# A change to a kernel

A Trainium2 kernel in raw Bass. Each change is traced through the code before it is run; then its result is given, and at the end why.

## The inputs

The reference program's inputs, by name, type and shape:

~~~text
x: float32 [8, 128, 256]
fside_S2_0: float32 [128]
ctx_2048: float32 [8, 128, 256]
L0_attn_Wq: float32 [256, 256]
L0_attn_bq: float32 [256]
L0_attn_Bq: float32 [16, 256]
L0_attn_Aq: float32 [256, 16]
L0_attn_Wk: float32 [256, 256]
L0_attn_bk: float32 [256]
L0_attn_Bk: float32 [16, 256]
L0_attn_Ak: float32 [256, 16]
L0_attn_Wv: float32 [256, 256]
L0_attn_bv: float32 [256]
L0_attn_Bv: float32 [16, 256]
L0_attn_Av: float32 [256, 16]
L0_attn_Wo: float32 [256, 256]
L0_attn_bo: float32 [256]
L0_attn_Bo: float32 [16, 256]
L0_attn_Ao: float32 [256, 16]
L0_xattn_k: float32 [16, 256]
L0_ffn_wg: float32 [256, 8]
L0_ffn_w1: float32 [8, 128, 256]
L0_ffn_w2: float32 [8, 256, 128]
~~~

## The kernel

This version passes the check below. Parts that the changes do not touch are left out, as marked.

~~~python
from contextlib import ExitStack
import concourse.bass as bass
from concourse import mybir
F32 = mybir.dt.float32
F32R = mybir.dt.float32r
I32 = mybir.dt.int32
ALU = mybir.AluOpType
ACT = mybir.ActivationFunctionType
AX = mybir.AxisListType
B = 8
S = 128
# ... lines 12 to 19 stand in the diff
NH = 16
CH = S // NH
E, TOP, HID = 8, 4, 128
EPS = 1e-5
NEWTON = 3
NEWTON_OPS = 1 + 4 * NEWTON
MATS = 4
Q, K, V, O = range(MATS)
# ... lines 28 to 32 left out
HID_BUFS = 4
ROOT_AT = 4, 6, 7
WARM = 13
AHEAD = 2
# ... lines 37 to 43 stand in the diff
            return stack.enter_context(nc.sbuf_tensor(name, shape, dt))
        def sem(name):
            return stack.enter_context(nc.semaphore(name))
        x_sb = sb("x_sb", [S, B, D])
        xT_sb = sb("xT_sb", [128, 2, C, S])
        ctx_r = sb("ctx_r", [S, B, D])
        ctx_c = sb("ctx_c", [128, B, C, S])
        w_sb = sb("w_sb", [128, MATS, C, D])
# ... lines 52 to 54 left out
        bqk_sb = sb("bqk_sb", [128, 2, C])
        bvo_sb = sb("bvo_sb", [128, 2, D])
# ... lines 57 to 59 left out
        ffn_hi = sb("ffn_hi", [128, FFN_W], F32R)
        ffn_lo = sb("ffn_lo", [128, FFN_W], F32R)
        wg_sb = sb("wg_sb", [128, C, E])
# ... lines 63 to 82 stand in the diff
        x2 = x_sb
        stats = sb("stats", [S, HB, 6])
        moments = sb("moments", [S, HB, 2])
# ... lines 86 to 93 left out
        vT = sb("vT", [128, B, C, S])
        skip_ctx = sb("skip_ctx", [S, B, D])
# ... lines 96 to 102 stand in the diff
        above = sb("above", [S, B, E * E])
        ties = sb("ties", [S, B, E * E])
        rank = sb("rank", [S, B, E])
        chosen = sb("chosen", [S, B, E])
        top = sb("top", [S, B])
# ... lines 108 to 119 stand in the diff
        ps_hidden, ps_expert = bank[3:5], [*bank[0:3], bank[5]]
        ps_gates = ps_expert[3], ps_turn[0]
        ld_w, ld_lora, ld_small, ld_const = [sem("ld_wqk"), sem("ld_wvo")], sem("ld_lora"), sem("ld_small"), sem("ld_const")
        ld_x, ld_ctx_rows, ld_ctx_cols = sem("ld_x"), sem("ld_ctx_rows"), sem("ld_ctx_cols")
        ld_wg, ld_ffn = sem("ld_wg"), sem("ld_ffn")
        ld_xT = [sem("ld_xT0"), sem("ld_xT1")]
        ld_toep = [sem(f"ld_toep{i}") for i in range(TOEP_SLOTS)]
        stored = sem("stored")
        lora_done, w_ready, cleared, xb_ready = sem("lora_done"), sem("w_ready"), sem("cleared"), sem("xb_ready")
# ... lines 129 to 138 stand in the diff
        offset_mult, offset_ready, offset_here = sem("offset_mult"), sem("offset_ready"), sem("offset_here")
        rooted = sem("rooted")
        vT_done, vT_ready, gated_ready, blocks_done, direct_ready, base_ready = (
            sem("vT_done"), sem("vT_ready"), sem("gated_ready"), sem("blocks_done"), sem("direct_ready"),
            sem("base_ready"))
        kv_ready, conv_done, z_ready, mixT_ready = sem("kv_ready"), sem("conv_done"), sem("z_ready"), sem("mixT_ready")
        mix_done, x2_summed, x2_ready = sem("mix_done"), sem("x2_summed"), sem("x2_ready")
# ... lines 146 to 148 left out
        w_hi_ready, w_lo_ready, x2T_split, h_split, skip_ready = (
# ... lines 150 to 160 left out
        def _(sp):
# ... lines 162 to 164 left out
            sp.dma_start(xT_sb[:, 0], xT[0]).then_inc(ld_xT[0], 16)
            sp.dma_start(w_sb[:, V:], WT[:, V:]).then_inc(ld_w[1], 16)
            sp.dma_start(xT_sb[:, 1], xT[1]).then_inc(ld_xT[1], 16)
            sp.dma_start(ctx_r[:], ctx_rows.rearrange("b s d -> s b d")).then_inc(ld_ctx_rows, 16)
            sp.dma_start(x_sb[:], x.rearrange("b s d -> s b d")).then_inc(ld_x, 16)
            sp.dma_start(ctx_c[:], ctx_cols).then_inc(ld_ctx_cols, 16)
            for u in range(TOEP_SLOTS):
# ... lines 172 to 182 stand in the diff
                with sp.Fori(TOEP_SLOTS if n == 0 else 0, NH - TOEP_SLOTS + 1, TOEP_SLOTS) as i:
                    for u in range(TOEP_SLOTS):
                        sp.wait_ge(conv_done, NH * n + i + u - TOEP_SLOTS + 1)
                        sp.dma_start(toep_sb[:, u], toep[bass.ds(i + u, 1)].rearrange("o p k m -> (o p) k m")
                                     ).then_inc(ld_toep[u], 16)
            with sp.Fori(0, B) as b:
                sp.wait_ge(final_ready, b + 1)
                sp.dma_start(out[bass.ds(b, 1)].rearrange("o s d -> (o s) d"),
                             final[:, bass.ds(b, 1), :].rearrange("s o d -> s (o d)")).then_inc(stored, 16)
            sp.wait_ge(stored, 16 * B)
        @block.scalar
        def _(act):
            act.dma_start(const_sb[:], consts).then_inc(ld_const, 16)
# ... lines 196 to 259 stand in the diff
            vT_out(B - 1)
            for part in range(W_PARTS // 2 + 1, W_PARTS):
                weights_hi(part, 1)
            def x2_norm(n):
                act.wait_ge(offset_ready if n == 0 else offset_here, 1)
                for q in range(HB):
                    nc.scalar.activation(x2[:, HB * n + q], x2[:, HB * n + q], ACT.Identity, bias=offset[:, q:q + 1],
                                         scale=rstd[:, q:q + 1]).then_inc(x2_ready, 1)
# ... lines 268 to 303 left out
        def _(pool):
            nc.gpsimd.memset(vz[:], 0.0).then_inc(cleared, 1)
# ... lines 306 to 318 stand in the diff
                if 0 in steps:
                    pool.wait_ge(guessed, call + 1)
                    nc.gpsimd.tensor_tensor(hv, v, minus_half[:, 0:n], ALU.mult).then_inc(newton, 1)
                for k in steps:
                    at = done + 1 + 4 * k
                    pool.wait_ge(newton, at)
                    nc.gpsimd.tensor_tensor(a, y, y, ALU.mult).then_inc(newton, 1)
                    pool.wait_ge(newton, at + 1)
                    nc.gpsimd.tensor_tensor(a, a, hv, ALU.mult).then_inc(newton, 1)
                    pool.wait_ge(newton, at + 2)
                    nc.gpsimd.tensor_tensor(a, a, three_halves[:, 0:n], ALU.add).then_inc(newton, 1)
                    pool.wait_ge(newton, at + 3)
                    nc.gpsimd.tensor_tensor(y, y, a, ALU.mult).then_inc(newton, 1)
            def row_offset(call):
                pool.wait_ge(newton, NEWTON_OPS * (call + 1))
                nc.gpsimd.tensor_tensor(offset[:], moments[:, :, 0], rstd[:], ALU.mult).then_inc(offset_mult, 1)
                pool.wait_ge(offset_mult, 1)
# ... lines 336 to 344 stand in the diff
                    pool.wait_ge(conv_done, k - CONV_BUFS + 1)
                shape = [128, HB * C, CH, CH]
                at = lambda t: t[:, half(n), :, bass.ds(CH * h, CH)].rearrange("p b c i -> p (b c) i")
                nc.gpsimd.tensor_tensor(
# ... lines 349 to 407 stand in the diff
            with pool.Fori(8, NH - 3, CONV_BUFS) as i:
                for u in range(CONV_BUFS):
                    products(0, i + u, u)
            base(B - 1, 1)
            pool.wait_ge(vT_ready, B)
            with pool.Fori(0, NH // CONV_BUFS - 1) as i:
# ... lines 414 to 421 left out
            def split_x2T(pair):
                pool.wait_ge(x2T_ready, 4 * (pair // 2) + 3 + pair % 2)
                at = lambda t: t[:, :, 2 * S * pair:2 * S * (pair + 1)]
# ... lines 425 to 450 left out
        def _(dve):
            def row(t, b):
                return t[:, bass.ds(b, 1), :].rearrange("p o d -> p (o d)")
            def statistics(rows, here=False, at=0):
                n = len(rows)
                cols = slice(at, at + n)
                dve.drain()
                for u, r in enumerate(rows):
                    nc.vector.bn_stats(stats[:, at + u], r)
                dve.drain()
                for u in range(n):
                    nc.vector.bn_aggr(moments[:, at + u], stats[:, at + u])
                dve.drain()
                v, y = nw_v[:, cols], rstd[:, cols]
                nc.vector.tensor_scalar(v, moments[:, cols, 1], EPS, None, ALU.add)
                if here:
                    nc.vector.tensor_scalar(nw_h[:, cols], moments[:, cols, 1], EPS, -0.5, ALU.add, ALU.mult)
                dve.drain()
                first_guess = nc.vector.tensor_scalar(y.bitcast(I32), v.bitcast(I32), -0.5, float(0x5F3759DF), ALU.mult,
                                                      ALU.add)
                if not here:
                    first_guess.then_inc(guessed, 1)
# ... lines 473 to 486 left out
            def layernorm(call, rows, outs, ready, at=0):
                if call is not None:
                    dve.wait_ge(newton, NEWTON_OPS * (call + 1))
                for u, (r, o) in enumerate(zip(rows, outs)):
                    nc.vector.tensor_scalar(o, r, moments[:, at + u, 0:1], rstd[:, at + u:at + u + 1], ALU.subtract,
                                            ALU.mult).then_inc(ready, 1)
            nc.vector.memset(warm[:], 0.0).then_inc(warm_ready, 1)
            def add_lora(m):
                dve.wait_ge(ld_w[m // 2], 16)
                dve.wait_ge(lora_done, m + 1)
                nc.vector.scalar_tensor_tensor(
                    out=w_sb[:, m].rearrange("p c d -> p (c d)"), in0=ps_lora[m][:], scalar=LORA,
                    in1=w_sb[:, m].rearrange("p c d -> p (c d)"), op0=ALU.mult, op1=ALU.add).then_inc(w_ready, 1)
            def v_out(b, slot):
                dve.wait_ge(v_done, b + 1)
                for e in range(2):
# ... lines 503 to 526 stand in the diff
            def direct_out(b):
# ... lines 528 to 569 stand in the diff
                    dve.wait_ge(mixT_ready, k - 1)
                nc.vector.tensor_tensor(
                    z[:, par % 2].rearrange("p (m i j) -> p m i j", i=CH, j=CH),
                    ps_conv[par][:].rearrange("p (m i j) -> p m i j", i=CH, j=CH),
                    ctx_c[:, half(n), :, bass.ds(CH * h, CH)].rearrange("p b c i -> p (b c) i").unsqueeze(3)
                    .to_broadcast([128, HB * C, CH, CH]), ALU.mult).then_inc(z_ready, 1)
            def gather(n, h, k, par):
                dve.wait_ge(z_ready, k + 1)
                nc.vector.tensor_reduce(
                    mixT[:, half(n), :, bass.ds(CH * h, CH)].rearrange("p b c i -> p (b c) i"),
                    z[:, par % 2].rearrange("p (m i j) -> p m j i", i=CH, j=CH), AX.X, ALU.add).then_inc(mixT_ready, 1)
            def two_heads(n, h, u):
                k = NH * n + h
                first = isinstance(k, int) and k == 0
                query(n, h, k, u, first)
# ... lines 585 to 599 stand in the diff
            with dve.Fori(2 * CONV_BUFS, NH - 3, CONV_BUFS) as i:
                two_heads(0, i, 0)
                two_heads(0, i + 2, 2)
            def x2_sum(pair):
                dve.wait_ge(mix_done, pair + 1)
                for b in (2 * pair, 2 * pair + 1):
                    dve.wait_ge(base_ready, b + 1)
# ... lines 607 to 718 left out
        def _(pe):
            mm = nc.tensor.matmul
            turn_block = nc.tensor.transpose
            pe.wait_ge(warm_ready, 1)
            for _ in range(WARM):
                mm(bank[0][:, 0:S], warm[:], warm[:], start=True, stop=True)
            pe.wait_ge(ld_lora, 32)
            def lora(m):
                for c in range(C):
# ... lines 728 to 787 stand in the diff
                last.then_inc(vT_done, 1)
            def convolve(k, slot, first=False):
                pe.wait_ge(ld_toep[slot], 4 * (k - slot) + 16)
                pe.wait_ge(kv_ready, k + 1)
                if not first:
                    pe.wait_ge(z_ready, k - CONV_BUFS + 1)
                near, far = toep_sb[:, slot, 0], toep_sb[:, slot, 1]
                chunk = lambda t, c: t.rearrange("p (b c n) -> p b c n", b=HB, c=C)[:, :, c]
                mm(ps_conv[slot][:], near, kv[:, slot], start=True, stop=False)
                mm(chunk(ps_conv[slot][:], 1), far, chunk(kv[:, slot], 0), start=False, stop=True).then_inc(conv_done, 1)
# ... lines 798 to 862 stand in the diff
                    convolve(i + u, u)
            def turn_mix(pair):
                for b in (2 * pair, 2 * pair + 1):
                    for c in range(C):
                        at = (b % 2) * D + c * 128
                        last = turn_block(ps_turn[b // 2 % 2][:, at:at + 128], mixT[:, b, c], ident)
                last.then_inc(mix_done, 1)
            def turn_x2(n):
                for b in range(HB * n, HB * n + HB):
                    pe.wait_ge(x2_ready, b + 1)
                    for c in range(C):
                        at = (b % 2) * D + c * 128
# ... lines 875 to 903 left out
            def hidden(p, e, first=False):
# ... lines 905 to 909 left out
                for c in range(C):
                    at = lambda t: t[:, c, bass.ds(2 * S * p, 2 * S)]
# ... lines 912 to 914 left out
            def expert(p, e, first=False):
# ... lines 916 to 919 left out
                for u in range(2):
                    at = lambda t: t[:, e % HID_BUFS, u * S:(u + 1) * S]
# ... lines 922 to 957 left out
def kernel(**inputs):
# ... lines 959 to 966 left out
    padded = np.zeros((NH, 128 + D), k.dtype)
    padded[:, 128:] = k
    m, l = np.arange(128)[:, None], np.arange(128)[None, :]
    toep = np.stack([padded[:, 128 + 128 * part + l - m] for part in range(2)], axis=2)
    consts = np.zeros((128, CONSTS), np.float32)
# ... lines 972 to 980 stand in the diff
        "x": x,
        "xT": x.reshape(B, S, C, 128).transpose(0, 3, 2, 1),
# ... lines 983 to 1004 left out
~~~

## The check

Each version is built for the chip and then run in the instruction-level simulator with its race detector on. The run must end, and the outputs must be finite and agree with the reference within bounds. A version can fail by a data race, a semaphore race, a deadlock, NaN or inf, wrong values, a read of memory that it has not written, or a refusal by the build. The simulator fills memory that was never written with NaN and refuses most reads of bytes that still belong to an earlier tile.

## Change 1, to the kernel above

~~~diff
--- before.py
+++ after.py
@@ -12,8 +12,9 @@
 D = 256
 C = D // 128
 HEADS, HD = 16, 16
-GROUPS = 4
-GH = HEADS // GROUPS
+GH = 4
+TILES = 2
+CHUNKS = B * C
 RANK = 16
 LORA = 8.0 / RANK
 SCALE = HD ** -0.5
@@ -37,7 +38,7 @@
 FFN_W = C * E * HID + E * D
 W_PARTS = 8
 W_PART = FFN_W // W_PARTS
-IDENT, BLOCK, HMASK, TRI, CONSTS = 0, 128, 256, 264, 328
+IDENT, BLOCK, HMASK, TRI, CONSTS = 0, 128, 256, 260, 324
 def program(nc, x, xT, ctx_rows, ctx_cols, WT, loraB, loraA, bqk, bvo, skip_bias, toep, ffnT, wgT, consts, out):
     with ExitStack() as stack:
         def sb(name, shape, dt=F32):
@@ -63,20 +64,21 @@
         const_sb = sb("const_sb", [128, CONSTS])
         ident = const_sb[:, IDENT:IDENT + 128]
         block_ones = const_sb[:, BLOCK:BLOCK + 128]
-        head_mask = const_sb[:, HMASK:HMASK + 8].rearrange("p (e w) -> p e w", e=2)
+        head_mask = const_sb[:, HMASK:HMASK + GH]
         earlier = const_sb[:, TRI:TRI + E * E]
         warm = sb("warm", [128, S])
         warmed = sb("warmed", [128, 1])
         qT = sb("qT", [128, 2, C, S])
         kT = sb("kT", [128, 2, C, S])
-        kM = sb("kM", [128, 2, C, 2, GH, S])
+        kM = sb("kM", [128, 2, C, GH, S])
         vz = sb("vz", [S, 2, C, 2, GH, 2 * HD])
-        rowmax = sb("rowmax", [S, 2, GH])
-        bound = sb("bound", [S, 2, GH])
-        prob_sum = sb("prob_sum", [S, 2, GH])
-        inv_sum = sb("inv_sum", [S, 2, GH])
-        probs = sb("probs", [S, 2, GH * S])
-        probsT = sb("probsT", [S, 2, GH * S])
+        bq_scaled = sb("bq_scaled", [128, C])
+        bound = sb("bound", [S, C, TILES, GH])
+        prob_sum = sb("prob_sum", [S, 2, C, TILES, GH])
+        inv_sum = sb("inv_sum", [S, HEADS])
+        probs = sb("probs", [S, C, TILES, GH * S])
+        probsT = sb("probsT", [S, C, HEADS // C, S])
+        invT = sb("invT", [128, D])
         attnT = sb("attnT", [128, C, S])
         x1 = sb("x1", [S, B, D])
         x1_now = sb("x1_now", [S, 2, D])
@@ -96,7 +98,7 @@
         gated = direct = skip_ctx
         z = sb("z", [128, 2, HB * C * CH * CH])
         mixT = vT
-        x2T = kM[:, 0].rearrange("p c e w s -> p c (e w s)")
+        x2T = kM[:].rearrange("p u c w s -> p u (c w s)")
         x2T_hi = sb("x2T_hi", [128, C, B * S], F32R)
         x2T_lo = sb("x2T_lo", [128, C, B * S], F32R)
         gate = sb("gate", [S, B, E])
@@ -108,12 +110,12 @@
         soft = sb("soft", [S, B, E])
         total = sb("total", [S, B])
         weight = sb("weight", [S, B, E])
-        hT = probs.rearrange("p e (f s) -> p (e f) s", f=2)
+        hT = probs[:, 0].rearrange("p e (f s) -> p (e f) s", f=2)
         hT_hi = sb("hT_hi", [HID, HID_BUFS, 2 * S], F32R)
         hT_lo = sb("hT_lo", [HID, HID_BUFS, 2 * S], F32R)
         final = x1
         bank = [stack.enter_context(nc.psum_tensor(f"bank{i}", [128, 512], F32)) for i in range(8)]
-        ps_scores, ps_turned = bank[0:2], bank[2:4]
+        ps_heads = [bank[0:2], bank[2:4]]
         ps_attn, ps_qk, ps_v, ps_o = bank[4], bank[5], bank[6], bank[7]
         ps_lora = bank[4:8]
         ps_conv, ps_turn = [bank[5], *bank[0:3]], bank[6:8]
@@ -129,10 +131,10 @@
         warm_ready = sem("warm_ready")
         qk_done, v_done, qk_ready, v_ready, kM_ready = (
             sem("qk_done"), sem("v_done"), sem("qk_ready"), sem("v_ready"), sem("kM_ready"))
-        scores_done, max_ready, bound_ready, probs_ready, inv_ready, scaled_ready, turned_done, probsT_ready = (
-            sem("scores_done"), sem("max_ready"), sem("bound_ready"), sem("probs_ready"), sem("inv_ready"),
-            sem("scaled_ready"), sem("turned_done"),
-            sem("probsT_ready"))
+        scores_done, bound_ready, probs_ready, turned_done, probsT_ready, bq_ready = (
+            sem("scores_done"), sem("bound_ready"), sem("probs_ready"), sem("turned_done"), sem("probsT_ready"),
+            sem("bq_ready"))
+        inv_ready, inv_turned, invT_ready = sem("inv_ready"), sem("inv_turned"), sem("invT_ready")
         pv_done, attnT_ready, o_done = sem("pv_done"), sem("attnT_ready"), sem("o_done")
         x1_summed, x1_ready = sem("x1_summed"), sem("x1_ready")
         guessed, newton = sem("guessed"), sem("newton")
@@ -172,11 +174,9 @@
                 sp.dma_start(toep_sb[:, u], toep[u]).then_inc(ld_toep[u], 16)
             sp.dma_start(wg_sb[:], wgT).then_inc(ld_wg, 16)
             sp.dma_start(ffn_sb[:], ffnT[:, 0:FFN_W // 2]).then_inc(ld_ffn, 16)
-            with sp.Fori(2, B - 1, 2) as i:
-                for slot in range(2):
-                    sp.wait_ge(v_done, i + slot - 1)
-                    sp.dma_start(xT_sb[:, slot], xT[bass.ds(i + slot, 1)].rearrange("o p c s -> (o p) c s")
-                                 ).then_inc(ld_xT[slot], 16)
+            for b in range(2, B):
+                sp.wait_ge(v_done, b - 1)
+                sp.dma_start(xT_sb[:, b % 2], xT[b]).then_inc(ld_xT[b % 2], 16)
             sp.wait_ge(w_lo_ready, W_PARTS // 2)
             sp.dma_start(ffn_sb[:], ffnT[:, FFN_W // 2:]).then_inc(ld_ffn, 16)
             for n in range(HALVES):
@@ -196,64 +196,69 @@
             act.dma_start(bqk_sb[:], bqk).then_inc(ld_small, 16)
             act.dma_start(bvo_sb[:], bvo.partition_broadcast(128)).then_inc(ld_small, 16)
             act.dma_start(skip_sb[:], skip_bias).then_inc(ld_small, 16)
-            def qk_out(b, slot):
-                act.wait_ge(qk_done, b + 1)
-                for c in range(C):
-                    for m, buf in ((Q, qT), (K, kT)):
-                        nc.scalar.activation(buf[:, slot, c], ps_qk[:, (2 * c + m) * S:(2 * c + m + 1) * S],
-                                             ACT.Identity, bias=bqk_sb[:, m, c:c + 1]).then_inc(qk_ready, 1)
-            def exp(G, par, first=False):
-                act.wait_ge(bound_ready, G + 1)
-                if not first:
-                    act.wait_ge(turned_done, G - 1)
-                for w in range(GH):
-                    ins = nc.scalar.activation(probs[:, par, w * S:(w + 1) * S], ps_scores[par][:, w * S:(w + 1) * S],
-                                               ACT.Exp, bias=bound[:, par, w:w + 1], scale=SCALE,
-                                               accum_out=prob_sum[:, par, w:w + 1])
+            def qk_out(m):
+                b, c = m // C, m % C
+                ps = ps_attn if m == 1 else ps_qk
+                at = c if m > 1 else 0
+                act.wait_ge(qk_done, m + 1)
+                nc.scalar.activation(qT[:, b % 2, c], ps[:, 2 * at * S:(2 * at + 1) * S], ACT.Identity,
+                                     bias=bq_scaled[:, c:c + 1], scale=SCALE).then_inc(qk_ready, 1)
+                nc.scalar.activation(kT[:, b % 2, c], ps[:, (2 * at + 1) * S:(2 * at + 2) * S], ACT.Identity,
+                                     bias=bqk_sb[:, K, c:c + 1]).then_inc(qk_ready, 1)
+            def exp(n, t):
+                b, c = n // C, n % C
+                act.wait_ge(bound_ready, 2 * n + t + 1)
+                for r in range(GH):
+                    ins = nc.scalar.activation(probs[:, c, t, r * S:(r + 1) * S], ps_heads[c][t][:, r * S:(r + 1) * S],
+                                               ACT.Exp, bias=bound[:, c, t, r:r + 1],
+                                               accum_out=prob_sum[:, b % 2, c, t, r:r + 1])
                 ins.then_inc(probs_ready, 1)
-            def turned_out(G, par, first=False):
-                act.wait_ge(turned_done, G + 1)
-                if not first:
-                    act.wait_ge(pv_done, G - 1)
-                nc.scalar.copy(probsT[:, par], ps_turned[par][:]).then_inc(probsT_ready, 1)
+            def turned_out(n, t):
+                c = n % C
+                act.wait_ge(turned_done, 2 * n + t + 1)
+                if n >= C:
+                    act.wait_ge(pv_done, n - C + 1)
+                nc.scalar.copy(probsT[:, c, GH * t:GH * (t + 1)].rearrange("p r s -> p (r s)"), ps_heads[c][t][:]
+                               ).then_inc(probsT_ready, 1)
+            def inv_out(b):
+                act.wait_ge(inv_turned, b + 1)
+                nc.scalar.copy(invT[:], ps_attn[:, D:2 * D]).then_inc(invT_ready, 1)
             def vT_out(b):
                 act.wait_ge(vT_done, b + 1)
-                nc.scalar.copy(vT[:, bass.ds(b, 1)].rearrange("p o c s -> p (o c s)"), ps_v[:, D:2 * D]
-                               ).then_inc(vT_ready, 1)
+                nc.scalar.copy(vT[:, b].rearrange("p c s -> p (c s)"), ps_v[:, D:2 * D]).then_inc(vT_ready, 1)
             def weights_hi(part, second):
                 nc.scalar.copy(ffn_hi[:, bass.ds(W_PART * part, W_PART)],
                                ffn_sb[:, bass.ds(W_PART * (part - W_PARTS // 2 * second), W_PART)]).then_inc(w_hi_ready, 1)
-            def step(b, slot, before=2, last=False, part=None):
-                for g in range(GROUPS):
-                    G = GROUPS * b + g
-                    if not last or g < GROUPS - 1:
-                        exp(G + 1, (g + 1) % 2, before == 0 and g == 0)
-                    if g == 0 and not last:
-                        if before:
-                            act.wait_ge(scores_done, GROUPS * b)
-                            act.wait_ge(kM_ready, 4 * b)
-                        qk_out(b + 1, 1 - slot)
-                    if g == GROUPS - 1 and before == 2:
-                        vT_out(b - 2)
-                    turned_out(G, g % 2, before == 0 and g < 2)
-                    if g == 2 and part is not None:
-                        weights_hi(part, 0)
             act.wait_ge(warm_ready, 1)
             nc.scalar.activation(warmed[:], warm[:, 0:1], ACT.Exp)
             act.wait_ge(ld_small, 48)
-            qk_out(0, 0)
+            act.wait_ge(bq_ready, 1)
+            qk_out(0)
+            qk_out(1)
             act.wait_ge(ld_ctx_rows, 16)
             nc.scalar.activation(skip_ctx[:].rearrange("p b d -> p (b d)"), ctx_r[:].rearrange("p b d -> p (b d)"),
                                  ACT.Copy, scale=skip_sb[:, 0:1]).then_inc(skip_ready, 1)
-            exp(0, 0, True)
-            step(0, 0, before=0)
-            step(1, 1, before=1)
-            act.wait_ge(ld_ffn, 16)
-            with act.Fori(2, B - 3, 2) as i:
-                step(i, 0, part=i - 2)
-                step(i + 1, 1, part=i - 1)
-            step(B - 2, 0)
-            step(B - 1, 1, last=True)
+            for n in range(CHUNKS):
+                b, c = n // C, n % C
+                exp(n, 0)
+                if n > 0:
+                    turned_out(n - 1, 1)
+                if n + 2 < CHUNKS:
+                    qk_out(n + 2)
+                if c == 0 and b >= 4:
+                    vT_out(b - 4)
+                exp(n, 1)
+                turned_out(n, 0)
+                if c == 0 and b >= 1:
+                    inv_out(b - 1)
+                if c == 1 and 2 <= b < 2 + W_PARTS // 2:
+                    if b == 2:
+                        act.wait_ge(ld_ffn, 16)
+                    weights_hi(b - 2, 0)
+            turned_out(CHUNKS - 1, 1)
+            inv_out(B - 1)
+            vT_out(B - 4)
+            vT_out(B - 3)
             vT_out(B - 2)
             act.wait_ge(ld_ffn, 32)
             weights_hi(W_PARTS // 2, 1)
@@ -306,13 +311,14 @@
             nc.gpsimd.memset(minus_half[:], -0.5).then_inc(cleared, 1)
             nc.gpsimd.memset(three_halves[:], 1.5).then_inc(cleared, 1)
             nc.gpsimd.memset(minus_one[:], -1.0).then_inc(cleared, 1)
-            def mask_keys(b, slot):
-                for c in range(C):
-                    pool.wait_ge(qk_ready, 4 * b + 2 * c + 2)
-                    for e in range(2):
-                        nc.gpsimd.tensor_tensor(
-                            kM[:, slot, c, e], kT[:, slot, c].unsqueeze(1).to_broadcast([128, GH, S]),
-                            head_mask[:, e].unsqueeze(2).to_broadcast([128, GH, S]), ALU.mult).then_inc(kM_ready, 1)
+            def mask_keys(m):
+                b, c = m // C, m % C
+                pool.wait_ge(qk_ready, 2 * m + 2)
+                if m >= 2 * C:
+                    pool.wait_ge(scores_done, 2 * (m - 2 * C) + 2)
+                nc.gpsimd.tensor_tensor(
+                    kM[:, b % 2, c], kT[:, b % 2, c].unsqueeze(1).to_broadcast([128, GH, S]),
+                    head_mask.unsqueeze(2).to_broadcast([128, GH, S]), ALU.mult).then_inc(kM_ready, 1)
             def inverse_root(call, n, steps=range(NEWTON)):
                 done = NEWTON_OPS * call
                 v, hv, a, y = nw_v[:, 0:n], nw_h[:, 0:n], nw_a[:, 0:n], rstd[:, 0:n]
@@ -336,9 +342,7 @@
                 nc.gpsimd.tensor_tensor(offset[:], offset[:], minus_one[:], ALU.mult).then_inc(offset_ready, 1)
             def base(b, slot):
                 pool.wait_ge(direct_ready, b + 1)
-                row = x1[:, bass.ds(b, 1), :].rearrange("p o d -> p (o d)")
-                nc.gpsimd.tensor_tensor(row, x1_now[:, slot], direct[:, bass.ds(b, 1), :].rearrange("p o d -> p (o d)"),
-                                        ALU.add).then_inc(base_ready, 1)
+                nc.gpsimd.tensor_tensor(x1[:, b], x1_now[:, slot], direct[:, b], ALU.add).then_inc(base_ready, 1)
             def products(n, h, slot, first=False):
                 k = NH * n + h
                 if not first:
@@ -349,59 +353,54 @@
                     kv[:, slot].rearrange("p (m i j) -> p m i j", i=CH, j=CH), at(vT).unsqueeze(3).to_broadcast(shape),
                     at(ctx_c).unsqueeze(2).to_broadcast(shape), ALU.mult).then_inc(kv_ready, 1)
             pool.wait_ge(ld_const, 16)
-            mask_keys(0, 0)
-            mask_keys(1, 1)
+            mask_keys(0)
+            mask_keys(1)
             def with_bias(b):
-                one = x_sb[:, bass.ds(b, 1), :].rearrange("p o d -> p (o d)")
-                nc.gpsimd.tensor_tensor(one, one, bvo_sb[:, 1], ALU.add).then_inc(xb_ready, 1)
+                nc.gpsimd.tensor_tensor(x_sb[:, b], x_sb[:, b], bvo_sb[:, 1], ALU.add).then_inc(xb_ready, 1)
             def gate_direct(b, slot):
                 pool.wait_ge(x1_ready, b + 1)
-                nc.gpsimd.tensor_tensor(gated[:, bass.ds(b, 1), :].rearrange("p o d -> p (o d)"), x1_now[:, slot],
-                                        skip_ctx[:, bass.ds(b, 1), :].rearrange("p o d -> p (o d)"), ALU.mult
-                                        ).then_inc(gated_ready, 1)
+                nc.gpsimd.tensor_tensor(gated[:, b], x1_now[:, slot], skip_ctx[:, b], ALU.mult).then_inc(gated_ready, 1)
             def weights_lo(part, second):
                 pool.wait_ge(w_hi_ready, part + 1)
                 cut = bass.ds(W_PART * part, W_PART)
                 whole = ffn_sb[:, bass.ds(W_PART * (part - W_PARTS // 2 * second), W_PART)]
                 nc.gpsimd.tensor_tensor(ffn_lo[:, cut], whole, ffn_hi[:, cut].bitcast(F32), ALU.subtract
                                         ).then_inc(w_lo_ready, 1)
-            pool.wait_ge(ld_x, 16)
-            pool.wait_ge(ld_small, 48)
-            with_bias(0)
             pool.wait_ge(cleared, CLEARED)
-            def step(b, slot, before=2, last=False, part=None, root=True):
-                if not last:
-                    pool.wait_ge(scores_done, GROUPS * b)
-                    mask_keys(b + 1, 1 - slot)
-                if before == 2:
-                    gate_direct(b - 2, slot)
-                with_bias(b)
-                if part is not None:
-                    weights_lo(part, 0)
-                if before == 2:
-                    base(b - 2, slot)
-                if root:
-                    inverse_root(b - 1, 1)
-            step(1, 1, before=1)
-            pool.wait_ge(skip_ready, 1)
-            with pool.Fori(2, B - 3, 2) as i:
-                step(i, 0, part=i - 2)
-                step(i + 1, 1, part=i - 1)
-            step(B - 2, 0, root=False)
+            for n in range(CHUNKS):
+                b, c = n // C, n % C
+                if n + 2 < CHUNKS:
+                    mask_keys(n + 2)
+                if n == 0:
+                    pool.wait_ge(ld_x, 16)
+                    pool.wait_ge(ld_small, 48)
+                if c == 0:
+                    with_bias(b)
+                    if b == 3:
+                        pool.wait_ge(skip_ready, 1)
+                    if b >= 3:
+                        gate_direct(b - 3, (b - 3) % 2)
+                    if 3 <= b < 3 + W_PARTS // 2:
+                        weights_lo(b - 3, 0)
+                elif b >= 2:
+                    inverse_root(b - 2, 1)
+                    if b >= 4:
+                        base(b - 4, b % 2)
             pool.wait_ge(ld_ctx_cols, 16)
             pool.wait_ge(vT_ready, HB)
             products(0, 0, 0, True)
             products(0, 1, 1, True)
-            inverse_root(B - 3, 1)
+            gate_direct(B - 3, 1)
             products(0, 2, 2, True)
+            inverse_root(B - 2, 1)
             products(0, 3, 3, True)
-            step(B - 1, 1, last=True)
+            base(B - 4, 0)
             products(0, 4, 0)
             gate_direct(B - 2, 0)
             products(0, 5, 1)
-            inverse_root(B - 1, 1, (0,))
+            base(B - 3, 1)
+            inverse_root(B - 1, 1)
             products(0, 6, 2)
-            inverse_root(B - 1, 1, range(1, NEWTON))
             products(0, 7, 3)
             base(B - 2, 0)
             gate_direct(B - 1, 1)
@@ -503,24 +502,24 @@
                     cut = lambda t: t.rearrange("p (c w e d) -> p c w e d", c=C, w=GH, e=2)[:, :, :, e, :]
                     nc.vector.tensor_tensor(vz[:, slot, :, e, :, HD * e:HD * (e + 1)], cut(ps_v[:, 0:D]),
                                             cut(bvo_sb[:, 0]), ALU.add).then_inc(v_ready, 1)
-            def row_bound(G, par, first=False):
-                dve.wait_ge(scores_done, G + 1)
-                nc.vector.tensor_reduce(rowmax[:, par], ps_scores[par][:].rearrange("p (h k) -> p h k", h=GH), AX.X,
-                                        ALU.max).then_inc(max_ready, 1)
-                if not first:
-                    dve.wait_ge(probs_ready, G - 1)
-                dve.wait_ge(max_ready, G + 1)
-                nc.vector.tensor_scalar(bound[:, par], rowmax[:, par], -SCALE, None, ALU.mult).then_inc(bound_ready, 1)
-            def scale(G, par):
-                dve.wait_ge(probs_ready, G + 1)
-                nc.vector.reciprocal(inv_sum[:, par], prob_sum[:, par]).then_inc(inv_ready, 1)
-                dve.wait_ge(inv_ready, G + 1)
-                heads = probs[:, par].rearrange("p (h k) -> p h k", h=GH)
-                nc.vector.tensor_tensor(heads, heads, inv_sum[:, par].unsqueeze(2).to_broadcast([S, GH, S]), ALU.mult
-                                        ).then_inc(scaled_ready, 1)
+            def row_bound(n, t):
+                c = n % C
+                dve.wait_ge(scores_done, 2 * n + t + 1)
+                if n >= C:
+                    dve.wait_ge(probs_ready, 2 * (n - C) + t + 1)
+                nc.vector.tensor_reduce(bound[:, c, t], ps_heads[c][t][:].rearrange("p (h k) -> p h k", h=GH), AX.X,
+                                        ALU.max, negate=True).then_inc(bound_ready, 1)
+            def inverse(b):
+                dve.wait_ge(probs_ready, 2 * C * (b + 1))
+                nc.vector.reciprocal(inv_sum[:], prob_sum[:, b % 2].rearrange("p c t r -> p (c t r)")
+                                     ).then_inc(inv_ready, 1)
             def attn_out(b):
-                dve.wait_ge(pv_done, GROUPS * b + GROUPS)
-                nc.vector.tensor_copy(attnT[:].rearrange("p c s -> p (c s)"), ps_attn[:, 0:D]).then_inc(attnT_ready, 1)
+                dve.wait_ge(pv_done, C * b + C)
+                dve.wait_ge(invT_ready, b + 1)
+                if b > 0:
+                    dve.wait_ge(o_done, b)
+                nc.vector.tensor_tensor(attnT[:].rearrange("p c s -> p (c s)"), ps_attn[:, 0:D], invT[:], ALU.mult
+                                        ).then_inc(attnT_ready, 1)
             def residual(b):
                 dve.wait_ge(o_done, b + 1)
                 nc.vector.tensor_tensor(row(x1, b), ps_o[:, 0:D], row(x_sb, b), ALU.add).then_inc(x1_summed, 1)
@@ -528,42 +527,40 @@
                 dve.wait_ge(blocks_done, b + 1)
                 nc.vector.tensor_tensor(row(direct, b), ps_o[:, D:2 * D], row(ctx_r, b), ALU.mult
                                         ).then_inc(direct_ready, 1)
-            def step(b, slot, before=2, last=False):
-                for g in range(GROUPS):
-                    G = GROUPS * b + g
-                    scale(G, g % 2)
-                    if g < 2 or not last:
-                        row_bound(G + 2, g % 2)
-                    if g == 0 and before:
-                        attn_out(b - 1)
-                    if g == 1 and not last:
-                        v_out(b + 1, 1 - slot)
-                    if g == 2 and before:
-                        dve.wait_ge(xb_ready, b)
-                        residual(b - 1)
-                    if g == 2 and before == 2:
-                        layernorm(b - 2, [row(x1, b - 2)], [x1_now[:, slot]], x1_ready)
-                    if g == 3 and before == 2:
-                        direct_out(b - 2)
-                    if g == 3 and before:
-                        statistics([row(x1, b - 1)])
+            dve.wait_ge(ld_small, 48)
+            nc.vector.tensor_scalar(bq_scaled[:], bqk_sb[:, Q], SCALE, None, ALU.mult).then_inc(bq_ready, 1)
             for m in (Q, K, V):
                 add_lora(m)
-            row_bound(0, 0, True)
-            row_bound(1, 1, True)
+            for n in range(C):
+                for t in range(TILES):
+                    row_bound(n, t)
             add_lora(O)
-            dve.wait_ge(ld_small, 48)
             dve.wait_ge(cleared, CLEARED)
             v_out(0, 0)
-            step(0, 0, before=0)
-            step(1, 1, before=1)
-            dve.wait_ge(ld_ctx_rows, 16)
+            for n in range(CHUNKS):
+                b, c = n // C, n % C
+                if 0 < n < CHUNKS - 1:
+                    for t in range(TILES):
+                        row_bound(n + 1, t)
+                if c == 0:
+                    if b >= 3:
+                        layernorm(b - 3, [x1[:, b - 3]], [x1_now[:, (b - 3) % 2]], x1_ready)
+                    if b >= 2:
+                        dve.wait_ge(xb_ready, b - 1)
+                        residual(b - 2)
+                    if b >= 1:
+                        attn_out(b - 1)
+                    if b >= 2:
+                        statistics([x1[:, b - 2]])
+                else:
+                    if b + 1 < B:
+                        v_out(b + 1, (b + 1) % 2)
+                    inverse(b)
+                    if b == 4:
+                        dve.wait_ge(ld_ctx_rows, 16)
+                    if b >= 4:
+                        direct_out(b - 4)
             dve.wait_ge(ld_ctx_cols, 16)
-            with dve.Fori(2, B - 3, 2) as i:
-                step(i, 0)
-                step(i + 1, 1)
-            step(B - 2, 0)
-            step(B - 1, 1, last=True)
             def query(n, h, k, par, first=False):
                 dve.wait_ge(conv_done, k + 1)
                 if not first:
@@ -585,15 +582,20 @@
                 query(n, h + 1, k + 1, u + 1, first)
                 gather(n, h, k, u)
                 gather(n, h + 1, k + 1, u + 1)
+            layernorm(B - 3, [x1[:, B - 3]], [x1_now[:, 1]], x1_ready)
+            dve.wait_ge(xb_ready, B)
+            residual(B - 2)
             attn_out(B - 1)
+            statistics([x1[:, B - 2]])
             two_heads(0, 0, 0)
+            direct_out(B - 4)
             layernorm(B - 2, [x1[:, B - 2]], [x1_now[:, 0]], x1_ready)
-            dve.wait_ge(xb_ready, B)
             residual(B - 1)
             statistics([x1[:, B - 1]])
             two_heads(0, 2, 2)
+            direct_out(B - 3)
+            two_heads(0, 4, 0)
             direct_out(B - 2)
-            two_heads(0, 4, 0)
             layernorm(B - 1, [x1[:, B - 1]], [x1_now[:, 1]], x1_ready)
             two_heads(0, 6, 2)
             direct_out(B - 1)
@@ -728,60 +730,78 @@
                     last = mm(ps_lora[m][:, c * D:(c + 1) * D], loraB_sb[:, m, c * 128:(c + 1) * 128], loraA_sb[:, m],
                               start=True, stop=True)
                 last.then_inc(lora_done, 1)
-            def project_qk(b, slot, first=False):
-                pe.wait_ge(ld_xT[slot], 8 * (b - slot) + 16)
-                if not first:
-                    pe.wait_ge(qk_ready, 4 * b)
+            def project_qk(m):
+                b, c = m // C, m % C
+                ps = ps_attn if m == 1 else ps_qk
+                at = c if m > 1 else 0
+                pe.wait_ge(ld_xT[b % 2], 16 * (b // 2) + 16)
+                if m >= 2:
+                    pe.wait_ge(qk_ready, 2 * m - 2)
+                if m >= 2 * C:
+                    pe.wait_ge(kM_ready, m - 2 * C + 1)
+                for mat in (Q, K):
+                    for d in range(C):
+                        last = mm(ps[:, (2 * at + mat) * S:(2 * at + mat + 1) * S], w_sb[:, mat, d, c * 128:(c + 1) * 128],
+                                  xT_sb[:, b % 2, d], start=(d == 0), stop=(d == C - 1))
+                last.then_inc(qk_done, 1)
+            def project_v(b):
+                if b > 0:
+                    pe.wait_ge(v_ready, 2 * b)
+                if b >= 5:
+                    pe.wait_ge(vT_ready, b - 4)
+                for d in range(C):
+                    last = mm(ps_v[:, 0:D], xT_sb[:, b % 2, d], w_sb[:, V, d], start=(d == 0), stop=(d == C - 1))
+                last.then_inc(v_done, 1)
+            def scores(n):
+                b, c = n // C, n % C
+                pe.wait_ge(qk_ready, 2 * n + 1)
+                pe.wait_ge(kM_ready, n + 1)
+                if n >= C:
+                    pe.wait_ge(probsT_ready, 2 * (n - C) + 2)
+                for t in range(TILES):
+                    rows = slice(64 * t, 64 * t + 64)
+                    mm(ps_heads[c][t][:], qT[rows, b % 2, c], kM[rows, b % 2, c].rearrange("p w s -> p (w s)"), start=True,
+                       stop=True).then_inc(scores_done, 1)
+            def turn(n, t):
+                c = n % C
+                pe.wait_ge(probs_ready, 2 * n + t + 1)
+                for r in range(GH):
+                    last = turn_block(ps_heads[c][t][:, r * S:(r + 1) * S], probs[:, c, t, r * S:(r + 1) * S], ident)
+                last.then_inc(turned_done, 1)
+            def weigh(n):
+                b, c = n // C, n % C
+                pe.wait_ge(probsT_ready, 2 * n + 2)
+                if c == 0:
+                    pe.wait_ge(v_ready, 2 * b + 2)
+                    if b > 0:
+                        pe.wait_ge(attnT_ready, b)
+                for e in range(2):
+                    for w in range(GH):
+                        last = mm(ps_attn[32 * w:32 * w + 32, c * S:(c + 1) * S], vz[:, b % 2, c, e, w],
+                                  probsT[:, c, 2 * w + e], start=(c == 0 and e == 0), stop=(e == 1),
+                                  skip_group_check=True)
+                last.then_inc(pv_done, 1)
+            def turn_inverse(b):
+                pe.wait_ge(inv_ready, b + 1)
                 for c in range(C):
-                    for m in (Q, K):
-                        at = 2 * c + m
-                        for d in range(C):
-                            last = mm(ps_qk[:, at * S:(at + 1) * S], w_sb[:, m, d, c * 128:(c + 1) * 128],
-                                      xT_sb[:, slot, d], start=(d == 0), stop=(d == C - 1))
-                last.then_inc(qk_done, 1)
-            def project_v(b, slot, first=False):
-                if not first:
-                    pe.wait_ge(v_ready, 2 * b)
-                for d in range(C):
-                    last = mm(ps_v[:, 0:D], xT_sb[:, slot, d], w_sb[:, V, d], start=(d == 0), stop=(d == C - 1))
-                last.then_inc(v_done, 1)
-            def scores(b, g, slot, first=False):
-                c, e = g // 2, g % 2
-                if e == 0:
-                    pe.wait_ge(qk_ready, 4 * b + 2 * c + 1)
-                pe.wait_ge(kM_ready, 4 * b + 2 * c + e + 1)
-                if not first:
-                    pe.wait_ge(probs_ready, GROUPS * b + g - 1)
-                mm(ps_scores[e][:], qT[:, slot, c], kM[:, slot, c, e].rearrange("p w s -> p (w s)"), start=True,
-                   stop=True).then_inc(scores_done, 1)
-            def turn(G, par, first=False):
-                pe.wait_ge(scaled_ready, G + 1)
-                if not first:
-                    pe.wait_ge(probsT_ready, G - 1)
-                for n in range(GH):
-                    last = turn_block(ps_turned[par][:, n * S:(n + 1) * S], probs[:, par, n * S:(n + 1) * S], ident)
-                last.then_inc(turned_done, 1)
-            def weigh(b, g, slot, first=False):
-                c, e = g // 2, g % 2
-                G = GROUPS * b + g
-                pe.wait_ge(probsT_ready, G + 1)
-                if g == 0:
-                    pe.wait_ge(v_ready, 2 * b + 2)
-                    if not first:
-                        pe.wait_ge(attnT_ready, b)
-                for w in range(GH):
-                    last = mm(ps_attn[32 * w:32 * w + 32, c * S:(c + 1) * S], vz[:, slot, c, e, w],
-                              probsT[:, e, w * S:(w + 1) * S], start=(g == 0), stop=(g == GROUPS - 1),
-                              skip_group_check=True)
-                last.then_inc(pv_done, 1)
+                    heads = inv_sum[:, c * (HEADS // C):(c + 1) * (HEADS // C)]
+                    last = turn_block(ps_attn[:, D + c * S:D + (c + 1) * S],
+                                      heads.unsqueeze(2).to_broadcast([S, HEADS // C, HD]), ident)
+                last.then_inc(inv_turned, 1)
             def project_o(b):
                 pe.wait_ge(attnT_ready, b + 1)
+                if b > 0:
+                    pe.wait_ge(x1_summed, b)
+                if b >= 4:
+                    pe.wait_ge(direct_ready, b - 3)
                 for c in range(C):
                     last = mm(ps_o[:, 0:D], attnT[:, c], w_sb[:, O, c], start=(c == 0), stop=(c == C - 1))
                 last.then_inc(o_done, 1)
             def turn_x1(b, slot, v_before):
                 pe.wait_ge(v_ready, 2 * v_before)
                 pe.wait_ge(x1_ready, b + 1)
+                if b > 0:
+                    pe.wait_ge(vT_ready, b)
                 for c in range(C):
                     last = turn_block(ps_v[:, D + c * 128:D + (c + 1) * 128],
                                       x1_now[:, slot, c * 128:(c + 1) * 128], ident)
@@ -798,65 +818,63 @@
             def sum_channels(b, x1_before):
                 pe.wait_ge(gated_ready, b + 1)
                 pe.wait_ge(x1_summed, x1_before)
-                mm(ps_o[:, D:2 * D], block_ones, gated[:, bass.ds(b, 1), :].rearrange("p o d -> p (o d)"),
-                   start=True, stop=True).then_inc(blocks_done, 1)
-            def step(b, slot, before=2, last=False):
-                for g in range(GROUPS):
-                    if g < 2:
-                        scores(b, g + 2, slot)
-                    elif not last:
-                        scores(b + 1, g - 2, 1 - slot)
-                    if g == 0 and before and not last:
-                        project_qk(b + 1, 1 - slot)
-                    if g == 1 and not last:
-                        project_v(b + 1, 1 - slot)
-                    elif g == 1:
-                        convolve(0, 0, True)
-                    if g == 2 and before:
-                        project_o(b - 1)
-                    if g == GROUPS - 1 and before == 2:
-                        turn_x1(b - 2, slot, B if last else b + 2)
-                        sum_channels(b - 2, b)
-                    turn(GROUPS * b + g, g % 2, before == 0 and g < 2)
-                    if g > 0:
-                        weigh(b, g - 1, slot, before == 0)
-                    elif before:
-                        weigh(b - 1, GROUPS - 1, 1 - slot)
-                if before == 2:
-                    pe.wait_ge(vT_ready, b - 1)
+                if b > 0:
+                    pe.wait_ge(direct_ready, b)
+                mm(ps_o[:, D:2 * D], block_ones, gated[:, b], start=True, stop=True).then_inc(blocks_done, 1)
             for m in (Q, K, V):
                 lora(m)
             pe.wait_ge(w_ready, K + 1)
-            project_qk(0, 0, True)
+            project_qk(0)
+            project_qk(1)
             pe.wait_ge(w_ready, V + 1)
-            project_v(0, 0, True)
+            project_v(0)
             lora(O)
             pe.wait_ge(ld_const, 16)
             pe.wait_ge(cleared, CLEARED)
-            scores(0, 0, 0, True)
-            scores(0, 1, 0, True)
-            project_qk(1, 1)
-            step(0, 0, before=0)
-            step(1, 1, before=1)
-            with pe.Fori(2, B - 3, 2) as i:
-                step(i, 0)
-                step(i + 1, 1)
-            step(B - 2, 0)
-            step(B - 1, 1, last=True)
-            weigh(B - 1, GROUPS - 1, 1)
+            scores(0)
+            scores(1)
+            project_qk(2)
+            for n in range(CHUNKS):
+                b, c = n // C, n % C
+                turn(n, 0)
+                if 0 < n < CHUNKS - 1:
+                    scores(n + 1)
+                if n > 0:
+                    weigh(n - 1)
+                if c == 0 and b > 0:
+                    turn_inverse(b - 1)
+                turn(n, 1)
+                if n + 3 < CHUNKS:
+                    project_qk(n + 3)
+                if c == 0:
+                    if b + 1 < B:
+                        project_v(b + 1)
+                    if b >= 4:
+                        sum_channels(b - 4, b - 1)
+                else:
+                    if b >= 1:
+                        if b == 1:
+                            pe.wait_ge(w_ready, O + 1)
+                        project_o(b - 1)
+                    if b >= 3:
+                        turn_x1(b - 3, (b - 3) % 2, min(b + 2, B))
+            weigh(CHUNKS - 1)
+            turn_inverse(B - 1)
+            convolve(0, 0, True)
             convolve(1, 1, True)
+            sum_channels(B - 4, B - 1)
+            turn_x1(B - 3, 1, B)
             project_o(B - 1)
             convolve(2, 2, True)
+            convolve(3, 3, True)
+            sum_channels(B - 3, B)
             turn_x1(B - 2, 0, B)
-            convolve(3, 3, True)
-            sum_channels(B - 2, B)
             convolve(4, 0)
             convolve(5, 1)
+            sum_channels(B - 2, B)
             convolve(6, 2)
-            pe.wait_ge(vT_ready, B - 1)
             turn_x1(B - 1, 1, B)
             convolve(7, 3)
-            pe.wait_ge(direct_ready, B - 1)
             sum_channels(B - 1, B)
             with pe.Fori(2 * CONV_BUFS, NH - 3, CONV_BUFS) as i:
                 for u in range(CONV_BUFS):
@@ -972,9 +990,8 @@
     p = np.arange(128)
     consts[p, IDENT + p] = 1
     consts[:, BLOCK:BLOCK + 128] = p[:, None] // CH == p[None, :] // CH
-    for e in range(2):
-        for w in range(GH):
-            consts[:, HMASK + GH * e + w] = p // HD == 2 * w + e
+    for w in range(GH):
+        consts[:, HMASK + w] = p // HD % GH == w
     ex = np.arange(E)
     consts[:, TRI:TRI + E * E] = (ex[None, :] < ex[:, None]).reshape(-1)[None, :]
     arrays = {
~~~

### Trace

1. The hunks in order.
 - Constants: `GH = 4`, `TILES = 2`, `CHUNKS = 16`; `HMASK` shrinks to 4 columns.
 - Buffers: `kM` loses an axis, `probs`/`probsT` hold two chunks and eight heads per chunk, and `bq_scaled` and `invT` are new. `x2T`/`hT` are re-aliased, and `ps_heads` covers banks 0-3.
 - Semaphores: `bq_ready`, `inv_turned`, `invT_ready` are new; `max_ready`, `scaled_ready` go.
 - SP: the `xT` reload is unrolled.
 - ACT: `qk_out`, `exp`, `turned_out` run by chunk, `inv_out` by batch.
 - Pool: `mask_keys` per chunk; `gate_direct` lags 3 batches, `base` lags 4.
 - DVE: `row_bound`, `inverse`, `attn_out`; `layernorm` lags 3, `direct_out` 4.
 - PE: per-chunk scores, 64-row tiles, `turn_inverse`, new waits in `project_o`, `turn_x1`, `sum_channels`.
 - Host: the mask becomes `p // HD % GH == w`.

2. Arithmetic of heads. Row tile t and mask r select head 4t+r of a chunk. `weigh` reads `probsT[:, c, 2 * w + e]`, landing on rows 32w+16e = 16·head. `inv_sum` index c·8+4t+r is repeated over `HD`, so `invT` row 16·head+d matches `ps_attn`. Scaling q by `SCALE` with `bq_scaled` makes `negate=True` a valid bound. Values agree.

3. Aliases and space. `x2T` is [128, 2, 1024], with 1024 = B·S. `hT` from `probs[:, 0]` is [128, 4, 256], four hidden buffers. `kM` falls by 8 KiB, `probs` and `probsT` grow by 4 KiB each, and `invT` adds 1 KiB; growth is about 1 KiB.

4. Is `turn_inverse` legal? Its input is a zero-step [128, 8, 16] SBUF pattern whose partitions come from dim 0, and its output is 128 columns of one bank. The builder's shape test for `transpose` is not printed; nothing shown refuses it.

5. Banks 0-3. `turn(n, t)` overwrites the scores in place after `probs_ready` 2n+t+1, and that exp followed `bound_ready`, so the DVE read is finished too. `scores(n)` waits `probsT_ready` 2(n-2)+2. ACT runs `turned_out` in the order (0,0), (0,1), (1,0), so the count is exact. The two row tiles write different banks, as the Trainium skill's PSUM page requires.

6. Bank 5. Does `project_qk(3)` write columns 256:512 while `qk_out(2)` reads 0:256? `project_qk(3)` follows `turn(0, 1)`, which waits for `exp(0, 1)`, which ACT runs after `qk_out(2)`. Middle trip n=6: `project_qk(9)` follows `exp(6, 1)`, after `qk_out(8)`. Closed.

7. Bank 4. `weigh(2b-1)` ends a group before `turn_inverse(b-1)`; `weigh(2b)` comes an iteration later and waits `attnT_ready` b. `attn_out` waits `invT_ready`, so ACT and DVE reads are ordered. The start flag on c=0, e=0 clears each quadrant's bits, and c=1 then finds clear columns and overwrites. `inverse(b)` versus `turn_inverse(b-1)` on `inv_sum`: `exp(2b+1, 1)` follows `inv_out(b-1)` on ACT. Closed.

8. `xT` slots: b=2 waits `v_done` 1, after `project_qk(0)` and `(1)`. b=7 waits 6, and `project_v(5)` at n=8 follows `project_qk(11)`. Closed.

9. Bank 6: `project_v(5)` waits `vT_ready` 1; `turn_x1(0)` at n=7 waits `v_ready` 10, and `v_out(4)` is done by then. Closed.

10. Deadlock. At n=8, pool's `gate_direct(1)` needs `layernorm(1)` on DVE at n=8, behind `row_bound(9, t)`. Those scores need `mask_keys(9)`, issued by pool at n=7, earlier. `layernorm(1)` needs `inverse_root(1)`, also pool n=7. At n=9, `inverse_root(2)` needs `statistics` of batch 2 (DVE n=8), whose `residual(2)` needs `project_o(2)` at PE n=7. No cycle here.

11. Bank 7. `project_o(3)` runs at PE n=9, after `sum_channels(0)` at n=8. `direct_out(0)` runs on DVE at n=9, reading `ps_o[:, D:2 * D]`. Does anything hold `project_o(3)` back? Its wait on `direct_ready` starts at `b >= 4`, and for b=4 it asks for 1, already required by `sum_channels(1)`. `attnT_ready` 4 comes from DVE n=8, before `direct_out(0)`. `inverse(4)` and `turn(9, 1)` both start from the same `probs_ready` 20. PE's write to columns 0:D and DVE's read of D:2D share bank 7 with no order. The PSUM page says disjoint columns of one bank and quadrant still collide. The count fits the loop's b, one above the function's own argument.

12. `x1_now` slots. Pool at n=9 (b=4, c=1) runs
 `inverse_root(b - 2, 1)` and then `base(b - 4, b % 2)`: `inverse_root(2)`, then `base(0, 0)`, which reads `x1_now[:, 0]`. DVE at n=10 (b=5) runs `layernorm(b - 3, ..., [x1_now[:, (b - 3) % 2]], ...)`, so `layernorm(2)` writes `x1_now[:, 0]`. Its wait is `newton` 13·3 = 39, whose last increment is made by `inverse_root(2)`, before `base(0, 0)`.

13. Is there another chain from `base(0, 0)` to `layernorm(2)`? Before it, DVE at n=10 runs `row_bound(11, t)`, needing `scores(11)`, `kM_ready` 12, so `mask_keys(11)`, which pool issues at the start of n=9, ahead of `base`. `mask_keys(12)` follows `base`, but only `scores(12)` at n=11 needs it. `base_ready` has printed waits only in `x2_sum`, later. `direct_ready` orders `direct_out(0)` before `base`, not `base` before `layernorm(2)`. No chain exists.

14. Does this repeat? At n=11, `inverse_root(3)` then `base(1, 1)`; DVE n=12 `layernorm(3)` writes slot 1 after `newton` 52. Same gap. The removed pool step called `base(b - 2)` a step ahead of `inverse_root(b)`, the one that lets `layernorm(b)` write that slot, so the Newton count covered the read; the new lags, with `base(b - 4)` behind `inverse_root(b - 2)` in one iteration, lost that. Other readers of slot 0 are safe: `gate_direct(0)` ran at pool n=6, before `inverse_root(2)`, and `turn_x1(0)` ran at PE n=7, ahead of `scores(11)`.

15. Ranking. The missing order on `x1_now` concerns the same SBUF bytes between Pool and DVE. Bank 7 is likewise unordered from n=9 on. Both are missing orders present on every schedule, though actual overlap depends on timing. Values and counts otherwise hold and no cycle was found. The forecast is that the race detector stops the run, at bank 7 in batch 4 or at `x1_now` soon after.

Verdict before the run: it fails with a data race (chance of passing: 8 in 100).

### Result

The version was refused by the build.

~~~text
AssertionError: matmul: the stationary operand (lhsT) lowers to [[16, 128], [1, 8], [0, 16]], which must be a [K, M] pattern with exactly one free dimension (got 3 dims including the partition dim); slice or rearrange lhsT so its free dims merge (the compiler back end: "RHS AP can only have one free dimension")
  line 1019, in kernel: program(nc, *args, out)
  line 720, in program: @block.tensor
  line 845, in _: turn_inverse(b - 1)
  line 788, in turn_inverse: last = turn_block(ps_attn[:, D + c * S:D + (c + 1) * S],
~~~

## Trying a fix

The build refuses the stationary operand at `turn_inverse`. `heads.unsqueeze(2).to_broadcast([S, HEADS // C, HD])` lowers to 128 partitions, 8 heads at step 1 and 16 repeats at step 0; these two free dims cannot merge, while lhsT may have only one. The change's `turn_block` on the broadcast brought this in. `inv_sum` must therefore hold the repeats; `reciprocal` can write them, keeping `invT` and the semaphores. Two orders that steps 11 to 14 found missing are also mended: `project_o(b)` follows `sum_channels(b - 3)` and needs `direct_ready` b - 2; each `base` must precede the `inverse_root` two batches later. The tail repeats that slip: `inverse_root(B - 2, 1)` releases `layernorm(6)` onto slot 0 before `base(B - 4, 0)` reads it.

~~~diff
--- before.py
+++ after.py
@@ -76,5 +76,5 @@
         bound = sb("bound", [S, C, TILES, GH])
         prob_sum = sb("prob_sum", [S, 2, C, TILES, GH])
-        inv_sum = sb("inv_sum", [S, HEADS])
+        inv_sum = sb("inv_sum", [S, HEADS, HD])
         probs = sb("probs", [S, C, TILES, GH * S])
         probsT = sb("probsT", [S, C, HEADS // C, S])
@@ -384,7 +384,7 @@
                         weights_lo(b - 3, 0)
                 elif b >= 2:
-                    inverse_root(b - 2, 1)
                     if b >= 4:
                         base(b - 4, b % 2)
+                    inverse_root(b - 2, 1)
             pool.wait_ge(ld_ctx_cols, 16)
             pool.wait_ge(vT_ready, HB)
@@ -393,7 +393,7 @@
             gate_direct(B - 3, 1)
             products(0, 2, 2, True)
+            base(B - 4, 0)
             inverse_root(B - 2, 1)
             products(0, 3, 3, True)
-            base(B - 4, 0)
             products(0, 4, 0)
             gate_direct(B - 2, 0)
@@ -512,6 +512,6 @@
             def inverse(b):
                 dve.wait_ge(probs_ready, 2 * C * (b + 1))
-                nc.vector.reciprocal(inv_sum[:], prob_sum[:, b % 2].rearrange("p c t r -> p (c t r)")
-                                     ).then_inc(inv_ready, 1)
+                sums = prob_sum[:, b % 2].rearrange("p c t r -> p (c t r)")
+                nc.vector.reciprocal(inv_sum[:], sums.unsqueeze(2).to_broadcast([S, HEADS, HD])).then_inc(inv_ready, 1)
             def attn_out(b):
                 dve.wait_ge(pv_done, C * b + C)
@@ -787,5 +787,5 @@
                     heads = inv_sum[:, c * (HEADS // C):(c + 1) * (HEADS // C)]
                     last = turn_block(ps_attn[:, D + c * S:D + (c + 1) * S],
-                                      heads.unsqueeze(2).to_broadcast([S, HEADS // C, HD]), ident)
+                                      heads.rearrange("p h d -> p (h d)"), ident)
                 last.then_inc(inv_turned, 1)
             def project_o(b):
@@ -793,6 +793,6 @@
                 if b > 0:
                     pe.wait_ge(x1_summed, b)
-                if b >= 4:
-                    pe.wait_ge(direct_ready, b - 3)
+                if b >= 3:
+                    pe.wait_ge(direct_ready, b - 2)
                 for c in range(C):
                     last = mm(ps_o[:, 0:D], attnT[:, c], w_sb[:, O, c], start=(c == 0), stop=(c == C - 1))
~~~

Eight heads of 16 dense copies merge into 128 columns at step 1, so the operand has one free dim. `inv_sum` grows by 960 bytes per partition, and the broadcast input of `reciprocal` is a form not printed elsewhere. The new waits look free of cycles: `direct_out(4)` needs only convolutions 0 and 1 and `sum_channels(4)`, all ahead of `project_o(7)`. A race in left-out tail code, or a builder rule not yet reached, remains the main risk. Chance of passing: 72 in 100.

The patched version passed the check.

The patched version, not run on a chip, passed: the build accepts the dense operand. This cures the fault, keeping the change. The patch also puts `inverse_root` behind `base` and `project_o` behind `direct_out`; the refusal did not call for these orders, and no run tested them alone. In the forecast, "`direct_out(4)` needs only convolutions 0 and 1 and `sum_channels(4)`" is false: `attn_out(7)` precedes it on DVE, waiting `pv_done` 16 and `invT_ready` 8. Those too come from work ahead of `project_o(7)`.

## Why change 1 failed

The rule that decides comes from the builder: a transpose passes its data to the matmul as the stationary operand, which may have only one free dimension after lowering. A step-0 dimension of several repeats inside a step-1 dimension of several elements never merges. Before the change no printed line ran into this limit: `scale` gave the broadcast of `inv_sum` to a VectorE `tensor_tensor`, and `turn` transposed dense slices of `probs`.

On a chip. The build refuses this version, so no program exists and nothing reaches a chip.

The trace in hindsight. Step 4 went wrong. It described the operand correctly, "a zero-step [128, 8, 16] SBUF pattern", and then closed with "nothing shown refuses it". That left a stationary operand with two free dimensions standing because no rule against it was at hand. A comparison would have raised the doubt: the other printed transposes pass operands with a single free dimension, such as `probs[:, c, t, r * S:(r + 1) * S]`.

Steps 11 and 12 to 14 name two missing orders that the printed code supports, but the build stopped before any run, so neither was shown. The patched version has both orders: `base(b - 4, b % 2)` comes before `inverse_root(b - 2, 1)`, and `project_o` waits `direct_ready` at `b - 2` from `b >= 3`. The forecast of step 15, that the race detector stops the run, was wrong: the build refusal came before any race could be seen.

To carry over. When a change gives a TensorE transpose or matmul a sliced, rearranged or broadcast view as its stationary operand, write out that operand's step and count pairs and check that the free dimensions merge into one. A step-0 dimension of several repeats inside a step-1 dimension of several elements does not merge; one cure, used here, is to write the repeats out to a buffer where they lie at one even step.
